# Gate broadcast moved from matmuls to DRAM-scratch DMAs, uniform 97-column statistic groups, and a reordered step schedule

A Trainium2 kernel in raw Bass, reviewed for correctness before it was run.

## The reference

~~~python
import numpy as np
import jax
import jax.numpy as jnp
def _softmax(x, axis=-1):
    return jax.nn.softmax(x, axis=axis)
def _gelu(x):
    return jax.nn.gelu(x, approximate=True)
def _silu(x):
    return jax.nn.silu(x)
def _sigmoid(x):
    return jax.nn.sigmoid(x)
def _layernorm(x, axis=-1, eps=1e-05):
    m = jnp.mean(x, axis=axis, keepdims=True)
    v = jnp.var(x, axis=axis, keepdims=True)
    return (x - m) / jnp.sqrt(v + eps)
def _scatter_add(tgt, idx, src, axis=0):
    return tgt.at[idx].add(src)
def _segment_sum(src, seg, n):
    return jax.ops.segment_sum(src, seg, n)
kernel_name = 'mk_early_fusion_d1_tok_img512_r4_6033d2'
def setup_inputs(seed: int=0):
    np.random.seed(seed)
    _w = jnp.asarray
    def _rec_inputs():
        import jax
        import jax.numpy as jnp
        _rk = jax.random.key(seed)
        x = -0.000147625 + 0.999875 * jax.random.normal(jax.random.fold_in(_rk, 1), (64, 3, 224, 224), jnp.float32)
        txt = 0.00355565 + 0.408319 * jax.random.normal(jax.random.fold_in(_rk, 2), (64, 128, 128), jnp.float32)
        return (x, txt)
    x, txt = _rec_inputs()
    def _L0_tok_setup():
        import jax, jax.numpy as jnp
        import numpy as np
        N_PATCHES = 8
        PATCH = 28
        C = 3
        IN_D = C * PATCH * PATCH
        HID = 128
        SEQ = N_PATCHES * N_PATCHES + 1
        def _positional_embedding(seq_len, dim):
            i = np.arange(seq_len)[:, None].astype(np.float32)
            j = np.arange(dim)[None, :].astype(np.float32)
            ang = i / np.power(100000.0, j / dim)
            pe = np.where(j % 2 == 0, np.sin(ang), np.cos(ang))
            return jnp.asarray(pe, dtype=jnp.float32)
        key = jax.random.key(seed)
        k1, k2, k3, k4 = jax.random.split(key, 4)
        B = 64
        X = jax.random.normal(k1, (B, C, 224, 224), dtype=jnp.float32)
        bound = 1.0 / np.sqrt(IN_D)
        W = jax.random.uniform(k2, (HID, IN_D), minval=-bound, maxval=bound, dtype=jnp.float32)
        b = jax.random.uniform(k3, (HID,), minval=-bound, maxval=bound, dtype=jnp.float32)
        class_token = jax.random.uniform(k4, (1, HID), dtype=jnp.float32)
        pos_embed = _positional_embedding(SEQ, HID)
        return {'X': X, 'W': W, 'b': b, 'class_token': class_token, 'pos_embed': pos_embed}
    _L0_tok_all = _L0_tok_setup()
    _L0_tok_in = {k: v for k, v in _L0_tok_all.items() if k in ('W', 'b', 'class_token', 'pos_embed')}
    del _L0_tok_all
    def _L0_attn_setup():
        import jax, jax.numpy as jnp
        import numpy as np
        NUM_HEADS = 8
        NUM_GROUPS = 32
        EPS = 0.0001
        def group_norm(x, scale, bias):
            b, l, c = x.shape
            xg = x.reshape(b, l, NUM_GROUPS, c // NUM_GROUPS)
            mean = jnp.mean(xg, axis=(1, 3), keepdims=True)
            var = jnp.var(xg, axis=(1, 3), keepdims=True)
            xg = (xg - mean) * jax.lax.rsqrt(var + EPS)
            return xg.reshape(b, l, c) * scale + bias
        key = jax.random.key(seed)
        ks = jax.random.split(key, 6)
        bs, L, C = (4, 256, 128)
        hf = C // NUM_HEADS
        x = jax.random.normal(ks[0], (bs, L, C), dtype=jnp.float32)
        W_qkv = jax.random.normal(ks[1], (C, C * 2), dtype=jnp.float32) * (1.0 / C)
        gn_qkv_scale = jnp.ones((C * 2,), dtype=jnp.float32)
        gn_qkv_bias = jnp.zeros((C * 2,), dtype=jnp.float32)
        rel_emb = jax.random.normal(ks[2], (hf * 2, 2 * L - 1), dtype=jnp.float32) * (1.0 / hf)
        gn_out_scale = jnp.ones((C,), dtype=jnp.float32)
        gn_out_bias = jnp.zeros((C,), dtype=jnp.float32)
        return {'x': x, 'W_qkv': W_qkv, 'gn_qkv_scale': gn_qkv_scale, 'gn_qkv_bias': gn_qkv_bias, 'rel_emb': rel_emb, 'gn_out_scale': gn_out_scale, 'gn_out_bias': gn_out_bias}
    _L0_attn_all = _L0_attn_setup()
    _L0_attn_in = {k: v for k, v in _L0_attn_all.items() if k in ('W_qkv', 'gn_qkv_scale', 'gn_qkv_bias', 'rel_emb', 'gn_out_scale', 'gn_out_bias')}
    del _L0_attn_all
    def _L0_ffn_setup():
        import jax, jax.numpy as jnp
        import numpy as np
        K = 2
        key = jax.random.key(seed)
        ks = jax.random.split(key, 6)
        B, T, d, E, dff = (2, 512, 128, 8, 512)
        x = jax.random.normal(ks[0], (B, T, d), dtype=jnp.float32)
        Wg = jax.random.normal(ks[1], (d, E), dtype=jnp.float32) * 0.02
        W1 = jax.random.normal(ks[2], (E, d, dff), dtype=jnp.float32) * 0.02
        b1 = jnp.zeros((E, dff), dtype=jnp.float32)
        W2 = jax.random.normal(ks[3], (E, dff, d), dtype=jnp.float32) * 0.02
        b2 = jnp.zeros((E, d), dtype=jnp.float32)
        return {'x': x, 'Wg': Wg, 'W1': W1, 'b1': b1, 'W2': W2, 'b2': b2}
    _L0_ffn_all = _L0_ffn_setup()
    _L0_ffn_in = {k: v for k, v in _L0_ffn_all.items() if k in ('Wg', 'W1', 'b1', 'W2', 'b2')}
    del _L0_ffn_all
    return {'x': x, 'txt': txt, 'L0_tok_W': _L0_tok_in['W'], 'L0_tok_b': _L0_tok_in['b'], 'L0_tok_class_token': _L0_tok_in['class_token'], 'L0_tok_pos_embed': _L0_tok_in['pos_embed'], 'L0_attn_W_qkv': _L0_attn_in['W_qkv'], 'L0_attn_gn_qkv_scale': _L0_attn_in['gn_qkv_scale'], 'L0_attn_gn_qkv_bias': _L0_attn_in['gn_qkv_bias'], 'L0_attn_rel_emb': _L0_attn_in['rel_emb'], 'L0_attn_gn_out_scale': _L0_attn_in['gn_out_scale'], 'L0_attn_gn_out_bias': _L0_attn_in['gn_out_bias'], 'L0_ffn_Wg': _L0_ffn_in['Wg'], 'L0_ffn_W1': _L0_ffn_in['W1'], 'L0_ffn_b1': _L0_ffn_in['b1'], 'L0_ffn_W2': _L0_ffn_in['W2'], 'L0_ffn_b2': _L0_ffn_in['b2']}
def reference(x, txt, L0_tok_W, L0_tok_b, L0_tok_class_token, L0_tok_pos_embed, L0_attn_W_qkv, L0_attn_gn_qkv_scale, L0_attn_gn_qkv_bias, L0_attn_rel_emb, L0_attn_gn_out_scale, L0_attn_gn_out_bias, L0_ffn_Wg, L0_ffn_W1, L0_ffn_b1, L0_ffn_W2, L0_ffn_b2):
    import jax
    import jax.numpy as jnp
    def _L0_tok_ref(X, W, b, class_token, pos_embed):
        import jax, jax.numpy as jnp
        import numpy as np
        N_PATCHES = 8
        PATCH = 28
        C = 3
        IN_D = C * PATCH * PATCH
        HID = 128
        SEQ = N_PATCHES * N_PATCHES + 1
        def _positional_embedding(seq_len, dim):
            i = np.arange(seq_len)[:, None].astype(np.float32)
            j = np.arange(dim)[None, :].astype(np.float32)
            ang = i / np.power(100000.0, j / dim)
            pe = np.where(j % 2 == 0, np.sin(ang), np.cos(ang))
            return jnp.asarray(pe, dtype=jnp.float32)
        B = X.shape[0]
        patches = X.reshape(B, C, N_PATCHES, PATCH, N_PATCHES, PATCH)
        patches = patches.transpose(0, 2, 4, 1, 3, 5).reshape(B, N_PATCHES * N_PATCHES, IN_D)
        tokens = jnp.einsum('bpi,hi->bph', patches, W) + b
        cls = jnp.broadcast_to(class_token[None, :, :], (B, 1, HID))
        tokens = jnp.concatenate([cls, tokens], axis=1)
        return tokens * pos_embed[None, :, :]
    def _L0_attn_ref(x, W_qkv, gn_qkv_scale, gn_qkv_bias, rel_emb, gn_out_scale, gn_out_bias):
        import jax, jax.numpy as jnp
        import numpy as np
        NUM_HEADS = 8
        NUM_GROUPS = 32
        EPS = 0.0001
        def group_norm(x, scale, bias):
            b, l, c = x.shape
            xg = x.reshape(b, l, NUM_GROUPS, c // NUM_GROUPS)
            mean = jnp.mean(xg, axis=(1, 3), keepdims=True)
            var = jnp.var(xg, axis=(1, 3), keepdims=True)
            xg = (xg - mean) * jax.lax.rsqrt(var + EPS)
            return xg.reshape(b, l, c) * scale + bias
        bs, L, C = x.shape
        hf = C // NUM_HEADS
        qkv = x @ W_qkv
        qkv = group_norm(qkv, gn_qkv_scale, gn_qkv_bias)
        qkv = qkv.reshape(bs, L, NUM_HEADS, hf * 2).transpose((0, 2, 3, 1))
        q = qkv[:, :, :hf // 2]
        k = qkv[:, :, hf // 2:hf]
        v = qkv[:, :, hf:]
        rel_idx = jnp.arange(L)[:, None] - jnp.arange(L)[None, :] + (L - 1)
        rpe = rel_emb[:, rel_idx]
        rpe_q = rpe[:hf // 2]
        rpe_k = rpe[hf // 2:hf]
        rpe_v = rpe[hf:]
        logits = jnp.einsum('bhdi,bhdj->bhij', q, k) + jnp.einsum('bhdi,dij->bhij', q, rpe_k) + jnp.einsum('bhdi,dij->bhij', k, rpe_q)
        attn = jax.nn.softmax(logits, axis=3).astype(jnp.float32)
        wv = jnp.einsum('bhij,bhdj->bhdi', attn, v)
        wve = jnp.einsum('bhij,dij->bhdi', attn, rpe_v)
        out = (wv + wve).transpose((0, 3, 1, 2)).reshape(bs, L, C)
        return group_norm(out, gn_out_scale, gn_out_bias)
    def _L0_ffn_ref(x, Wg, W1, b1, W2, b2):
        import jax, jax.numpy as jnp
        import numpy as np
        K = 2
        logits = jnp.einsum('btd,de->bte', x, Wg)
        probs = jax.nn.softmax(logits, axis=-1)
        top_p, _top_i = jax.lax.top_k(probs, K)
        top_p = top_p / jnp.sum(top_p, axis=-1, keepdims=True)
        b2_sum = jnp.sum(b2, axis=0)
        out = jnp.zeros_like(x)
        for i in range(K):
            w_in = x * top_p[..., i:i + 1]
            h = jax.nn.gelu(jnp.einsum('btd,edf->ebtf', w_in, W1) + b1[:, None, None, :], approximate=False)
            out = out + jnp.einsum('ebtf,efd->btd', h, W2) + b2_sum
        return out
    h = _L0_tok_ref(x, L0_tok_W, L0_tok_b, L0_tok_class_token, L0_tok_pos_embed)
    h = jnp.concatenate([h, txt], axis=1)
    h = h + _L0_attn_ref(_layernorm(h, axis=-1), L0_attn_W_qkv, L0_attn_gn_qkv_scale, L0_attn_gn_qkv_bias, L0_attn_rel_emb, L0_attn_gn_out_scale, L0_attn_gn_out_bias)
    h = h + _L0_ffn_ref(_layernorm(h, axis=-1), L0_ffn_Wg, L0_ffn_W1, L0_ffn_b1, L0_ffn_W2, L0_ffn_b2)
    return h
_drawn_inputs = setup_inputs
def setup_inputs(seed=0):
    import zlib
    import numpy as np
    out = dict(_drawn_inputs(seed))
    spreads = {'L0_attn_gn_qkv_scale': (1.0, 0.2),
     'L0_attn_gn_qkv_bias': (0.0, 0.1),
     'L0_attn_gn_out_scale': (1.0, 0.2),
     'L0_attn_gn_out_bias': (0.0, 0.1),
     'L0_ffn_b1': (0.0, 0.1),
     'L0_ffn_b2': (0.0, 0.1)}
    factors = {}
    for name, (base, spread) in spreads.items():
        noise = np.random.default_rng([zlib.crc32(name.encode()), seed]).standard_normal(out[name].shape)
        drawn = base * np.exp(spread * noise) if base else spread * noise
        out[name] = jnp.asarray(drawn.astype(out[name].dtype))
    for name, factor in factors.items():
        out[name] = (out[name] * factor).astype(out[name].dtype)
    return out
~~~

## The kernel before

This version passed the check below.

Parts that the change does not touch are left out, as marked.

~~~python
from contextlib import ExitStack
import concourse.bass as bass
from concourse import mybir
F32 = mybir.dt.float32
F32R = mybir.dt.float32r
BF16 = mybir.dt.bfloat16
ACT = mybir.ActivationFunctionType
ALU = mybir.AluOpType
AX = mybir.AxisListType.X
P = 128
B, C_IN, IMG = 64, 3, 224
NP_, PATCH = 8, 28
NPATCH = NP_ * NP_
ROWS = C_IN * PATCH
TXT = 128
L = 1 + NPATCH + TXT
PAIRS = B // 2
T2 = 2 * L
H, HD, DK = 8, 16, 8
BH = 2 * H
OCT = 25
LP = 8 * OCT
RW = 2 * L - 1
GRP = 4
NG = (OCT + GRP - 1) // GRP
JC = [(0, 128), (128, L - 128)]
E, FF = 8, 512
NF = E * FF // P
RING = 8
LAG = 4
SUM_LAG = 2
GT = [(0, 97), (97, 97), (194, 96), (290, 96)]
GO = [0, 97, L, L + 96]
GW = 97
LN_EPS, GN_EPS = 1e-5, 1e-4
NB0 = 4
NT0 = B // NB0
QS0 = PATCH // 4
CO = {}
_at = 0
for _n, _w in (("ident", P), ("ones", P), ("cen", P), ("g8", P), ("g4", P), ("head", 2 * P), ("mask_bh", BH), ("mask_r", 8), ("mask_q", 8), ("place", HD + HD + HD)):
    CO[_n] = (_at, _w)
    _at += _w
NCONST = _at
EARLY = "txt mean1 var1 bc1 proj gmean gvar gaff nqk nv".split()
OUTPUT = "w2t ot otr ocopy".split()
SCHEDULE = (
    "c c vt qs0 am0 qs1 c c qs2 log0 am1 hkeep log1 qs3 log2 am2 txt log3 log4 log5 log6 am3 log7 log8 log9 log10 mean1 log11 log12 c qs4 var1 tr0 c c tr1 inv rel0 tr2 rel1 tr3 bc1 rel2 tr4 rel3 tr5 rel4 tr6 rel5 rel6 proj c pv0 rec0 gmean pv1 rec1 gvar place0 place1 c omean gaff c ovar c c c c c nqk c c oaff c c onorm c oh2 c c mean2 c c nv var2 top c gate c c gate2 c c bcast w2t w2t xin w2t a w2t ot a a otr hres ocopy"
).split()
AHEAD = SCHEDULE.count("a")
assert SCHEDULE.count("c") + AHEAD == NF and SCHEDULE.count("w2t") == LAG and AHEAD <= LAG
FILLS = (OCT + 1) // 2
QS = (0, 5, 10, 15, 20, OCT)
AM = (0, 7, 13, 19, OCT)
LOGS = 4
def piece_of(cuts, i):
    o = min(2 * i + 1, OCT - 1)
    return sum(o >= c for c in cuts[1:])
def is_first(t):
    return isinstance(t, int) and t == 0
def resident(nc, ctx):
    sb = lambda n, s: ctx.enter_context(nc.sbuf_tensor(n, s, F32))
    return dict(
# ... lines 64 to 75 left out
        rv_in=ctx.enter_context(nc.semaphore("rv_in")),
        w2_in=ctx.enter_context(nc.semaphore("w2_in")),
        const_in=ctx.enter_context(nc.semaphore("const_in")))
N_CONST = 16 * (13 + 8)
def patch_embed(nc, a, tok_scratch, R):
    with ExitStack() as ctx:
        sb = lambda n, s, d=F32: ctx.enter_context(nc.sbuf_tensor(n, s, d))
        sem = lambda n: ctx.enter_context(nc.semaphore(n))
# ... lines 84 to 88 left out
        ps = [ctx.enter_context(nc.psum_tensor(f"tok_ps{i}", [P, 512], F32)) for i in range(2)]
# ... lines 90 to 94 left out
        HALF = PATCH // 2
        X_ALL = 16 * C_IN * NB0
        def load(sp, i, slot):
            for b in range(NB0):
                for c in range(C_IN):
                    src = a["x"][bass.ds(i * NB0 + b, 1), c, :, :].rearrange("b (y r) w -> r (b y) w", r=PATCH)
                    dst = xt[c * PATCH:(c + 1) * PATCH, slot, b * NP_ * IMG:(b + 1) * NP_ * IMG]
                    sp.dma_start(dst.rearrange("r (y w) -> r y w", w=IMG), src).then_inc(x_in[slot], 16)
        def steps(slot, s0, s1):
            return xt[:, slot, :].rearrange("p (n s) -> p s n", s=PATCH)[:, s0:s1, :]
# ... lines 105 to 122 left out
        def _(pe):
            pe.wait_ge(w_in, 16)
            with pe.Fori(0, NT0 // 2) as k:
                for slot in range(2):
                    pe.wait_ge(tok_copied, k * 2 + slot + 1)
                    for s in range(PATCH):
                        if s % QS0 == 0:
                            half, part = divmod(s // QS0, 2)
                            pe.wait_ge((act_packed, dve_packed)[half], k * 4 + 2 * slot + part + 1)
                        m = nc.tensor.matmul(ps[slot][:, 0:n], wt[:, s, :], xs[:, slot, s, :], start=(s == 0), stop=(s == PATCH - 1))
                    m.then_inc(x_used, 1)
        @block.scalar
        def _(act):
            vec = R["vec"]
            for dst, src in [(R["con"][:, :], a["consts"]), (R["wq_z"][:, :], a["wq"]), (R["wk_z"][:, :], a["wk"]),
# ... lines 138 to 140 left out
                             (R["b2_s"][:, :], a["b2"])]:
                act.dma_start(dst, src).then_inc(R["const_in"], 16)
            for r in range(8):
                c0 = 126 - r
                act.dma_start(R["rw"][r:P - 7 + r:8, :], a["rel_rev"][:, c0:c0 + RW]).then_inc(R["const_in"], 16)
            def pack(k, slot):
                act.wait_ge(x_used, k * 2 + slot + 1)
# ... lines 148 to 150 left out
            def copy_tokens(k, slot):
                act.wait_ge(x_used, k * 2 + slot + 3)
                act.wait_ge(tok_out[slot], k * 16 + 16)
                nc.scalar.activation(tok[:, slot, :], ps[slot][:, 0:n], ACT.Copy).then_inc(tok_copied, 1)
                act.wait_ge(tok_copied, k * 2 + slot + 3)
                act.dma_start(tok_scratch[:, bass.ds(k * (2 * NB0) + slot * NB0, NB0), :],
# ... lines 157 to 174 left out
            dve.wait_ge(zeroed, 2)
            for slot in range(2):
                dve.sem_inc(tok_out[slot], 16)
            with dve.Fori(0, NT0 // 2) as k:
                for slot in range(2):
                    dve.wait_ge(x_used, k * 2 + slot + 1)
                    dve.wait_ge(x_in[slot], k * X_ALL + X_ALL)
                    for s in (HALF, HALF + QS0):
                        nc.vector.tensor_copy(xs[0:ROWS, slot, s:s + QS0, :], steps(slot, s, s + QS0)).then_inc(dve_packed, 1)
def fused_block(nc, txt, w1, tok_scratch, u_scratch, r_scratch, out, R):
    with ExitStack() as ctx:
        sb = lambda n, s, d=F32: ctx.enter_context(nc.sbuf_tensor(n, s, d))
        sem = lambda n: ctx.enter_context(nc.semaphore(n))
        con, wq_z, wk_z, wv_s, vec, pos_s, wg_s, b1_s, b2_s, rv, w2_s, rw = (
            R[n] for n in "con wq_z wk_z wv_s vec pos_s wg_s b1_s b2_s rv w2_s rw".split())
        K = {n: con[:, a:a + w] for n, (a, w) in CO.items()}
        ident, ones, g8, g4 = K["ident"], K["ones"], K["g8"], K["g4"]
        b2x2 = sb("b2x2", [P, 1])
        half = sb("half", [P, 3])
# ... lines 194 to 212 left out
        inv = sb("inv", [P, OCT, 8])
        lp = sb("lp", [P, OCT, L])
        pr = [sb(f"probs{c}", [P, OCT, BH, 8]) for c in range(2)]
        v_pad = [sb(f"v_pad{b}", [P, 2, H, 32]) for b in range(2)]
        top8 = sb("top8", [P, 4, 8])
        dl = sb("dl", [P, 8])
        wait_slot = sb("wait_slot", [P, 4])
        ep = sb("ep", [P, 8])
        r_bc = sb("r_bc", [P, T2])
        rs1, rs2 = sb("rs1", [P, 4]), sb("rs2", [P, 4])
        x_hi = sb("x_hi", [P, T2], F32R)
        x_lo = sb("x_lo", [P, T2], F32R)
        ratio = sb("ratio", [P, T2])
        hres = sb("hres", [P, T2])
        gelu1 = sb("gelu1", [P, RING, T2])
        gelu2 = sb("gelu2", [P, RING, T2])
        o_s = sb("o_s", [P, 4, P])
        wm = lp[:, :, 0:P].rearrange("p o (b r) -> p o b r", r=8)
        w1_st = [x[:, :, :, :].rearrange("p a b c -> p (a b c)")[:, 0:4 * FF] for x in pr]
        bank = [ctx.enter_context(nc.psum_tensor(f"bank{i}", [P, 512], F32)) for i in range(8)]
        zb, yb, lg, pv, misc = bank[0:2], bank[2], bank[3:5], bank[5:7], bank[7]
        lt = bank[3:7]
        LN = {"1": (misc, e1, e2, rs1), "2": (pv[0], t1, t2, rs2)}
        names = """w1_in w1_hi_ready w1_split setup_dve setup_pool setup_act tok_in txt_t h_ready qk_ready v_ready
            bn mv_ready gmean gspread gvar gve grstd affine_part affine norm q_spread a_spread a_masked u_out r_out log_ready max_done log_done
            vt v_copied tr_ready tr0_copied tr1_copied wm_done pv_done pv_ready inv_part inv_ready rec_done o_part obn omv omean ospread ovar ove orstd oaff_part oaffine
            onorm h2_ready logits top_done dl_ready e_ready e1_ready gap_ready p1_part p1_ready bcast_ready
            xp_done ffn_in xh_done gtmp otmp rel_ready z_ready z2_done g_done hres_done h_kept hs_done w2_done ot_ready o_t os_ready out_done""".split()
        S = {n: sem(n) for n in names}
        for n in ("const_in", "rv_in", "w2_in"):
            S[n] = R[n]
        for k in ("1", "2"):
            for n in ("mean", "delta", "square", "var", "vareps", "rstd", "rstd_bc", "x"):
                S[n + k] = sem(n + k)
        GS, GB, OS, OB, BT, CL = vec[:, 0:4], vec[:, 4:8], vec[:, 8:9], vec[:, 9:10], vec[:, 10:11], vec[:, 11:12]
        V2 = lambda t: t[:, 0:T2]
# ... lines 249 to 277 left out
            turn(attend, mlp, end, PAIRS - 1, None, None)
        def ring_wait(eng, sem_, f, n):
            eng.wait_ge(sem_, n * NF + f + 1)
        @block.sync
        def _(sp):
            def tokens(t, spread_free=lambda: None):
                sp.dma_start(tok[:, :, :], tok_scratch[:, bass.ds(t * 2, 2), :]).then_inc(S["tok_in"], 16)
                spread_free()
                sp.dma_start(txt_s[:, :, :], txt[bass.ds(t * 2, 2), :, :].rearrange("b t c -> t b c")).then_inc(S["tok_in"], 16)
            def repeat_rstd(t):
                sp.wait_ge(S["rstd1"], t + 1)
                for k, (a, b) in enumerate(zip(GO, GO[1:] + [T2])):
                    sp.dma_start(r_scratch[a:b].unsqueeze(1), rs1[0:b - a, k:k + 1]).then_inc(S["r_out"], 16)
                sp.wait_ge(S["r_out"], t * 64 + 64)
                sp.dma_start(r_bc[:, :], r_scratch[0:T2].unsqueeze(0).broadcast_to([P, T2])).then_inc(S["rstd_bc1"], 16)
            def spread(t):
                repeat_rstd(t)
                sp.wait_ge(S["norm"], t * 4 + 2)
                for src, x in enumerate((k_f, q_f)):
                    sp.dma_start(u_scratch[src, :, :, :].rearrange("d b i -> b d i"), x[:, :]).then_inc(S["u_out"], 16)
                sp.wait_ge(S["u_out"], t * 32 + 32)
                sp.dma_start(a_rep[:, :, :], u_scratch[:, :, :, :].rearrange("s d b i -> (s d) (b i)").unsqueeze(1)
                             .broadcast_to([2 * DK, 8, BH * LP])).then_inc(S["a_spread"], 16)
            def store(n):
                sp.wait_ge(S["os_ready"], n * 2 + 4)
                for k, (a, w) in enumerate(GT):
                    sp.dma_start(out[bass.ds(n * T2 + a, w), :], o_s[0:w, k, :]).then_inc(S["out_done"], 16)
            tokens(0)
            for piece in range(2):
                sp.dma_start(w1_st[piece].rearrange("d (e f) -> d e f", f=FF),
                             w1[4 * piece:4 * piece + 4, :, :].rearrange("e d f -> d e f")).then_inc(S["w1_in"], 16)
            for t in range(2):
                sp.wait_ge(S["h_ready"], t * 2 + 2)
                tokens(t + 1, lambda: sp.wait_ge(S["log_ready"], t * FILLS) if t else None)
                spread(t)
            with sp.Fori(0, PAIRS - 3) as n:
                sp.wait_ge(S["h_ready"], n * 2 + 6)
                tokens(n + 3, lambda: sp.wait_ge(S["log_ready"], n * FILLS + 2 * FILLS))
                spread(n + 2)
                store(n)
            sp.wait_ge(S["log_ready"], (PAIRS - 1) * FILLS)
            spread(PAIRS - 1)
            store(PAIRS - 3)
            store(PAIRS - 2)
            store(PAIRS - 1)
            sp.wait_ge(S["out_done"], 64 * PAIRS + 64)
        @block.tensor
        def _(pe):
            mm = nc.tensor.matmul
            def w2_step(f, n):
                if f == 0:
                    pe.wait_ge(S["os_ready"], n * 2 + 2)
                    pe.wait_ge(S["w2_in"], 16)
                pe.wait_ge(S["hs_done"], n * NF + f + 1 + RING)
                mm(yb[:, 0:T2], w2_s[:, f, :], gelu1[:, f % RING, :], start=(f == 0), stop=(f == NF - 1)).then_inc(S["w2_done"], 1)
            def mlp(f, n):
                if f == 0:
# ... lines 335 to 341 left out
                if f == 0:
                    pe.wait_ge(S["ffn_in"], n * 2 + 2)
                mm(z, w1_hi[:, w], x_lo[:, :], start=False, stop=True).then_inc(S["z_ready"], 1)
                if f >= LAG:
                    w2_step(f - LAG, n)
# ... lines 347 to 354 left out
            def mean_of(k, t):
                pe.wait_ge(S["h_ready" if k == "1" else "h2_ready"], t * 2 + 2)
                src = h[:, :, :].rearrange("p b l -> p (b l)") if k == "1" else h2[:, :]
                mm(LN[k][0][:, 0:T2], ones if k == "1" else K["cen"], src, start=True, stop=True).then_inc(S["mean" + k], 1)
            def var_of(k, t):
                ps, _, sq, _ = LN[k]
                pe.wait_ge(S["square" + k], t + 1)
                for i, a in enumerate(GO):
                    m = mm(ps[0:GW, i:i + 1], sq[:, a:a + GW], ones[:, 0:1], start=True, stop=True)
                m.then_inc(S["var" + k], 1)
                if k == "2":
                    for i, a in enumerate(GO):
                        m = mm(pv[1][0:GW, 8 * i:8 * i + 8], t1[:, a:a + GW], wg_s[:, :], start=True, stop=True)
                    m.then_inc(S["logits"], 1)
            def broadcast(ps, cols):
                for i, a in enumerate(GO):
                    m = mm(ps[:, a:a + GW], cols[0:GW, i:i + 1].broadcast_to([GW, P]), ident[0:GW, 0:GW],
                           start=True, stop=True)
                return m
            def transpose_v(t):
                pe.wait_ge(S["norm"], t * 4 + 4)
                for b in range(2):
                    for c, (j0, jn) in enumerate(JC):
                        i = nc.tensor.transpose(misc[0:jn, (2 * b + c) * P:(2 * b + c + 1) * P],
                                                e2[:, b * L + j0:b * L + j0 + jn], ident)
                i.then_inc(S["vt"], 1)
            def attend(s, t):
                if s == "txt":
# ... lines 383 to 392 left out
                elif s == "proj":
# ... lines 394 to 398 left out
                    i.then_inc(S["qk_ready"], 1)
                    mm(lg[0][:, 0:T2], wv_s[:, :], V2(e2), start=True, stop=True).then_inc(S["v_ready"], 1)
                elif s == "gmean":
                    pe.wait_ge(S["mv_ready"], t * 4 + 4)
                    mm(lg[1][:, 0:4], g8, mv[:, :, 0], start=True, stop=True).then_inc(S["gmean"], 1)
                elif s == "gvar":
                    pe.wait_ge(S["gspread"], t + 1)
                    mm(lg[1][:, 0:4], g8, gst[:, 3, :], start=True, stop=True).then_inc(S["gvar"], 1)
                elif s == "vt":
                    transpose_v(t)
                elif s[:3] == "log":
                    i = int(s[3:])
                    if i == 0 or piece_of(QS, i) > piece_of(QS, i - 1):
                        pe.wait_ge(S["q_spread"], t * (len(QS) - 1) + piece_of(QS, i) + 1)
                    if i == 0 or piece_of(AM, i) > piece_of(AM, i - 1):
                        pe.wait_ge(S["a_masked"], t * (len(AM) - 1) + piece_of(AM, i) + 1)
                    if i >= LOGS:
                        pe.wait_ge(S["log_done"], t * FILLS + i - LOGS + 1)
                    for k in range(2 if 2 * i + 1 < OCT else 1):
                        o = 2 * i + k
                        dst = lt[(i + 2) % LOGS][:, k * 256:k * 256 + L]
                        mm(dst, q_bd[:, o, :, :], k_f[:, 0:L], start=True, stop=False)
                        m = mm(dst, a_bd[:, o, :, :], rw[:, 192 - 8 * o:192 - 8 * o + L], start=False, stop=True)
                    m.then_inc(S["log_ready"], 1)
                elif s[:2] == "tr":
                    g = int(s[2])
                    octs = range(g * GRP, min(OCT, (g + 1) * GRP))
                    for c, (j0, jn) in enumerate(JC):
                        if g == 0:
                            pe.wait_ge(S["log_done"], t * FILLS + FILLS - 2 + c)
                        else:
                            pe.wait_ge(S[f"tr{c}_copied"], t * NG + g)
# ... lines 431 to 449 left out
                elif s[:3] == "rel":
# ... lines 451 to 455 left out
                    if g == 0:
                        pe.wait_ge(S["log_done"], t * FILLS + FILLS)
                    elif g >= 2:
                        pe.wait_ge(S["wm_done"], t * NG + g - 1)
# ... lines 460 to 473 left out
                                   wm[:, :, H * b + hh, :], start=False, stop=(e == 1), skip_group_check=True,
                                   tile_position=(0, 32 * j))
                    m.then_inc(S["pv_ready"], 1)
                elif s == "omean":
                    pe.wait_ge(S["omv"], t * 2 + 2)
                    mm(pv[0][:, 0:2], g4, mv_o[:, :, 0], start=True, stop=True).then_inc(S["omean"], 1)
                elif s == "ovar":
                    pe.wait_ge(S["ospread"], t + 1)
                    mm(pv[0][:, 0:2], g4, gst_o[:, 3, 0:2], start=True, stop=True).then_inc(S["ovar"], 1)
                elif s == "bcast":
                    pe.wait_ge(S["p1_ready"], t + 1)
                    broadcast(pv[1], ep[:, 4:8])
                    broadcast(pv[0], ep[:, 0:4]).then_inc(S["bcast_ready"], 1)
            pe.wait_ge(S["const_in"], N_CONST)
            pe.wait_ge(S["setup_dve"], 7)
            turns(pe, attend, mlp, end, lambda: pe.wait_ge(S["w1_split"], 2))
        @block.vector
        def _(dve):
            v = nc.vector
            def carry_wait(k):
                v.memset(wait_slot[:, k:k + 1], 0.0)
            def mlp(f, n):
                dve.wait_ge(S["z_ready"], n * NF + f + 1)
                ring_wait(dve, S["hs_done"], f, n)
                v.tensor_tensor(gelu2[:, f % RING, :], zb[f % 2][:, 0:T2], ratio[:, :], ALU.mult).then_inc(S["z2_done"], 1)
            def end(s, n, _f):
                if s == "ot":
                    dve.wait_ge(S["w2_done"], n * NF + NF + RING)
                    dve.wait_ge(S["hres_done"], n + 1)
                    v.tensor_tensor(hres[:, :], yb[:, 0:T2], hres[:, :], ALU.add).then_inc(S["ot_ready"], 1)
                elif s == "ocopy":
                    dve.wait_ge(S["o_t"], n + 1)
                    dve.wait_ge(S["out_done"], n * 64 + 64)
                    v.tensor_copy(o_s[0:GW, 0:2, :], yb[0:GW, 0:2 * P].rearrange("p (k c) -> p k c", k=2)).then_inc(S["os_ready"], 1)
                    v.tensor_copy(o_s[0:96, 2:4, :], yb[0:96, 2 * P:4 * P].rearrange("p (k c) -> p k c", k=2)).then_inc(S["os_ready"], 1)
            def layernorm(s, k, t):
                src = h[:, :, :].rearrange("p b l -> p (b l)") if k == "1" else h2[:, :]
                ps, delta, sq, rs = LN[k]
                if s == "mean":
                    dve.wait_ge(S["mean" + k], t + 1)
                    if k == "1":
                        v.tensor_tensor(V2(delta), src, ps[:, 0:T2], ALU.subtract).then_inc(S["delta" + k], 1)
                    else:
                        v.tensor_copy(V2(delta), ps[:, 0:T2]).then_inc(S["delta" + k], 1)
                    dve.wait_ge(S["delta" + k], t + 1)
                    v.tensor_tensor(V2(sq), V2(delta), V2(delta), ALU.mult).then_inc(S["square" + k], 1)
                elif s == "var":
                    dve.wait_ge(S["var" + k], t + 1)
                    v.tensor_scalar(rs[0:GW, 0:4], ps[0:GW, 0:4], LN_EPS, None, ALU.add).then_inc(S["vareps" + k], 1)
                else:
                    dve.wait_ge(S["rstd_bc" + k], t * 16 + 16)
                    v.tensor_tensor(V2(sq), V2(delta), r_bc[:, :], ALU.mult).then_inc(S["x" + k], 1)
            def group_spread(m, stats, gs, psum, ready, tmp, done, t):
                gm, dm, d2, spread = (gs[:, i, 0:m] for i in range(4))
                dve.wait_ge(ready, t + 1)
                v.tensor_copy(gm, psum)
                v.tensor_tensor(dm, stats[:, 0:m, 0], psum, ALU.subtract).then_inc(tmp, 1)
                dve.wait_ge(tmp, t * 2 + 1)
                v.tensor_tensor(d2, dm, dm, ALU.mult).then_inc(tmp, 1)
                dve.wait_ge(tmp, t * 2 + 2)
                v.tensor_tensor(spread, d2, stats[:, 0:m, 1], ALU.add).then_inc(done, 1)
            def group_affine(m, gs, rstd, part, done, scale, bias, t):
                gm, _, d2, _, rs, sc, bi = (gs[:, i, 0:m] for i in range(7))
                dve.wait_ge(rstd, t + 1)
                v.tensor_tensor(sc, scale, rs, ALU.mult).then_inc(part, 1)
                dve.wait_ge(part, t * 2 + 1)
                v.tensor_tensor(d2, gm, sc, ALU.mult).then_inc(part, 1)
                dve.wait_ge(part, t * 2 + 2)
                v.tensor_tensor(bi, bias, d2, ALU.subtract).then_inc(done, 1)
            def inverse_out(b, t):
                dve.wait_ge(S["pv_done"], t * 2 + b + 1)
                v.tensor_copy(t2[:, b * LP:b * LP + L], pv[b][:, 256:256 + L]).then_inc(S["rec_done"], 1)
            def attend(s, t):
                if s == "txt":
# ... lines 548 to 550 left out
                    v.scalar_tensor_tensor(out=h[:, :, 1:1 + NPATCH], in0=tok[:, :, :], scalar=BT,
                                           in1=pos_s[:, 1:].unsqueeze(1).broadcast_to([P, 2, NPATCH]),
                                           op0=ALU.add, op1=ALU.mult).then_inc(S["h_ready"], 1)
                    dve.wait_ge(S["txt_t"], t + 1)
                    v.tensor_copy(h[:, :, 1 + NPATCH:], misc[:, 0:2 * P].rearrange("p (b l) -> p b l", b=2)).then_inc(S["h_ready"], 1)
# ... lines 556 to 561 left out
                elif s == "proj":
                    dve.wait_ge(S["qk_ready"], t + 1)
                    v.bn_stats(st[:, 0, :], misc[:, 0:L]).then_inc(S["bn"], 1)
                    v.bn_stats(st[:, 1, :], misc[:, 256:256 + L]).then_inc(S["bn"], 1)
                    dve.wait_ge(S["v_ready"], t + 1)
                    for b in range(2):
                        v.bn_stats(st[:, 2 + b, :], lg[0][:, b * L:(b + 1) * L]).then_inc(S["bn"], 1)
                    dve.wait_ge(S["bn"], t * 4 + 4)
                    carry_wait(0)
                    for k in range(4):
                        v.bn_aggr(mv[:, k, :], st[:, k, :]).then_inc(S["mv_ready"], 1)
                elif s == "gmean":
                    group_spread(4, mv, gst, lg[1][:, 0:4], S["gmean"], S["gtmp"], S["gspread"], t)
                elif s == "gvar":
                    dve.wait_ge(S["gvar"], t + 1)
                    v.tensor_scalar(gst[:, 4, :], lg[1][:, 0:4], GN_EPS, None, ALU.add).then_inc(S["gve"], 1)
                elif s == "gaff":
# ... lines 579 to 599 left out
                elif s == "inv":
# ... lines 601 to 603 left out
                    v.tensor_tensor(inv[:, :, :], sm[:, 1, 0:OCT].unsqueeze(2).broadcast_to([P, OCT, 8]),
                                    K["mask_q"].unsqueeze(1).broadcast_to([P, OCT, 8]), ALU.mult).then_inc(S["inv_ready"], 1)
                elif s in ("rec0", "rec1"):
                    inverse_out(int(s[3]), t)
                elif s[:3] == "rel":
# ... lines 609 to 611 left out
                    v.tensor_tensor(wm[:, g * GRP:g * GRP + w, :, :],
                                    pv[g % 2][:, 0:w * P].rearrange("p (o b r) -> p o b r", o=w, r=8),
                                    K["mask_r"].unsqueeze(1).unsqueeze(1).broadcast_to([P, w, BH, 8]),
                                    ALU.mult).then_inc(S["wm_done"], 1)
                elif s in ("place0", "place1"):
                    b = int(s[5])
                    bs = slice(b * LP, b * LP + L)
                    dve.wait_ge(S["pv_ready"], t * 2 + b + 1)
                    dve.wait_ge(S["rec_done"], t * 2 + b + 1)
                    v.tensor_tensor(t1[:, bs], pv[b][:, 0:L], t2[:, bs], ALU.mult).then_inc(S["o_part"], 1)
                    dve.wait_ge(S["o_part"], t * 2 + b + 1)
                    v.bn_stats(st_o[:, b, :], t1[:, bs]).then_inc(S["obn"], 1)
                    dve.wait_ge(S["obn"], t * 2 + b + 1)
                    carry_wait(1 + b)
# ... lines 626 to 628 left out
                elif s == "ovar":
                    dve.wait_ge(S["ovar"], t + 1)
                    v.tensor_scalar(gst_o[:, 4, 0:2], pv[0][:, 0:2], GN_EPS, None, ALU.add).then_inc(S["ove"], 1)
                elif s == "oaff":
                    group_affine(2, gst_o, S["orstd"], S["oaff_part"], S["oaffine"],
                                 OS.broadcast_to([P, 2]), OB.broadcast_to([P, 2]), t)
                elif s == "oh2":
                    for b in range(2):
                        dve.wait_ge(S["onorm"], t * 2 + b + 1)
                        bs = slice(b * L, (b + 1) * L)
                        v.tensor_tensor(h2[:, bs], h2[:, bs], t2[:, b * LP:b * LP + L], ALU.add).then_inc(S["h2_ready"], 1)
                elif s == "top":
                    dve.wait_ge(S["logits"], t + 1)
                    carry_wait(3)
                    for k in range(4):
                        v.max(top8[0:GW, k, :], pv[1][0:GW, 8 * k:8 * k + 8]).then_inc(S["top_done"], 1)
                    dve.wait_ge(S["top_done"], t * 4 + 4)
                    v.tensor_tensor(dl[0:GW, 0:4], top8[0:GW, :, 1], top8[0:GW, :, 0], ALU.subtract).then_inc(S["gap_ready"], 1)
                elif s == "gate":
                    dve.wait_ge(S["gap_ready"], t + 1)
                    dve.wait_ge(S["rstd2"], t + 1)
                    v.tensor_tensor(dl[0:GW, 0:4], dl[0:GW, 0:4], rs2[0:GW, 0:4], ALU.mult).then_inc(S["dl_ready"], 1)
                elif s == "gate2":
                    dve.wait_ge(S["e_ready"], t + 1)
                    v.tensor_tensor(dl[0:GW, 4:8], ep[0:GW, 0:4], half[0:GW, 2:3].broadcast_to([GW, 4]), ALU.add).then_inc(S["e1_ready"], 1)
                    dve.wait_ge(S["e1_ready"], t + 1)
                    v.reciprocal(ep[0:GW, 4:8], dl[0:GW, 4:8]).then_inc(S["p1_part"], 1)
                    dve.wait_ge(S["p1_part"], t + 1)
                    v.tensor_tensor(ep[0:GW, 4:8], ep[0:GW, 4:8], rs2[0:GW, 0:4], ALU.mult).then_inc(S["p1_ready"], 1)
                elif s == "bcast":
                    dve.wait_ge(S["bcast_ready"], t + 1)
                    v.tensor_tensor(V2(t2), V2(t1), pv[1][:, 0:T2], ALU.mult).then_inc(S["xp_done"], 1)
                elif s == "xin":
                    if not is_first(t):
                        dve.wait_ge(S["z2_done"], t * NF)
                    v.tensor_copy(ratio[:, :], pv[0][:, 0:T2]).then_inc(S["ffn_in"], 1)
                    dve.wait_ge(S["xh_done"], t + 1)
                    v.tensor_tensor(x_lo[:, :], V2(t2), x_hi[:, :].bitcast(F32), ALU.subtract).then_inc(S["ffn_in"], 1)
                elif s == "hres":
                    if not is_first(t):
                        dve.wait_ge(S["o_t"], t)
                    v.tensor_tensor(hres[:, :], h2[:, :], b2x2[:, :].broadcast_to([P, T2]), ALU.add).then_inc(S["hres_done"], 1)
            z = S["setup_dve"]
            v.memset(q_f[:, :], 0.0); v.memset(k_f[:, :], 0.0).then_inc(z, 2)
            v.memset(half[:, 0:1], -0.5).then_inc(z, 1)
            v.memset(half[:, 2:3], 1.0)
            v.memset(half[:, 1:2], 2.718281828459045).then_inc(z, 1)
            v.memset(v_pad[0][:, :, :, :], 0.0); v.memset(v_pad[1][:, :, :, :], 0.0).then_inc(z, 1)
            dve.wait_ge(S["const_in"], N_CONST)
            for b in range(2):
                v.tensor_tensor(h[:, b, 0:1], CL, pos_s[:, 0:1], ALU.mult)
            v.tensor_reduce(b2x2[:, :], b2_s[:, :], AX, ALU.add).then_inc(z, 1)
            dve.wait_ge(z, 6)
            v.tensor_scalar(b2x2[:, :], b2x2[:, :], 2.0, None, ALU.mult).then_inc(z, 1)
            dve.sem_inc(S["out_done"], 64)
            dve.sem_inc(S["os_ready"], 2)
# ... lines 685 to 693 left out
        def _(act):
            a = nc.scalar.activation
            def mlp(f, n):
                act.wait_ge(S["z2_done"], n * NF + f + 1)
                ring_wait(act, S["w2_done"], f, n)
                a(gelu1[:, f % RING, :], zb[f % 2][:, 0:T2], ACT.Gelu, bias=b1_s[:, f:f + 1]).then_inc(S["g_done"], 1)
                a(gelu2[:, f % RING, :], gelu2[:, f % RING, :], ACT.Gelu, bias=b1_s[:, f:f + 1]).then_inc(S["g_done"], 1)
            def copy_v(t):
                act.wait_ge(S["vt"], t + 1)
                if not is_first(t):
                    act.wait_ge(S["pv_done"], t * 2)
# ... lines 705 to 710 left out
            def attend(s, t):
                sc, bi = gst[:, 5, :], gst[:, 6, :]
                if s == "nqk":
                    act.wait_ge(S["affine"], t + 1)
                    for k, dst in enumerate((q_f, k_f)):
                        a(dst[:, 0:L], misc[:, 256 * k:256 * k + L], ACT.Identity,
                          bias=bi[:, k:k + 1], scale=sc[:, k:k + 1]).then_inc(S["norm"], 1)
                elif s == "nv":
                    for b in range(2):
                        a(e2[:, b * L:(b + 1) * L], lg[0][:, b * L:(b + 1) * L], ACT.Identity,
                          bias=bi[:, 2 + b:3 + b], scale=sc[:, 2 + b:3 + b]).then_inc(S["norm"], 1)
                elif s == "vt":
                    copy_v(t)
# ... lines 724 to 744 left out
                elif s == "onorm":
                    act.wait_ge(S["oaffine"], t + 1)
                    for b in range(2):
                        bs = slice(b * LP, b * LP + L)
                        a(t2[:, bs], t1[:, bs], ACT.Identity, bias=gst_o[:, 6, b:b + 1], scale=gst_o[:, 5, b:b + 1]).then_inc(S["onorm"], 1)
                elif s == "xin":
                    act.wait_ge(S["xp_done"], t + 1)
                    a(x_hi[:, :], V2(t2), ACT.Copy).then_inc(S["xh_done"], 1)
            act.wait_ge(S["setup_dve"], 5)
            act.wait_ge(S["const_in"], N_CONST)
# ... lines 755 to 759 left out
        def _(pool):
# ... lines 761 to 767 left out
            def end(s, n, f):
                if s == "w2t" and f >= NF - SUM_LAG:
                    gelu_sum(f, n)
            def rsqrt(x, ready, done, t):
                pool.wait_ge(ready, t + 1)
                g.tensor_tensor(x, x, half[0:x.shape[0], 0:1].broadcast_to(list(x.shape)), ALU.pow).then_inc(done, 1)
            def attend(s, t):
                if s in ("var1", "var2"):
# ... lines 776 to 780 left out
                elif s[:2] == "qs":
                    o0, o1 = QS[int(s[2]):int(s[2]) + 2]
                    if s == "qs0":
                        pool.wait_ge(S["norm"], t * 4 + 2)
                        if not is_first(t):
                            pool.wait_ge(S["log_ready"], t * FILLS)
                    g.tensor_tensor(q_bd[:, o0:o1, :, :],
                                    q_f[:, 8 * o0:8 * o1].rearrange("p (o r) -> p o r", r=8).unsqueeze(2).broadcast_to([P, o1 - o0, BH, 8]),
                                    K["mask_bh"].unsqueeze(1).unsqueeze(3).broadcast_to([P, o1 - o0, BH, 8]), ALU.mult).then_inc(S["q_spread"], 1)
                elif s == "gate":
                    pool.wait_ge(S["dl_ready"], t + 1)
                    g.tensor_tensor(ep[0:GW, 0:4], half[0:GW, 1:2].broadcast_to([GW, 4]), dl[0:GW, 0:4], ALU.pow).then_inc(S["e_ready"], 1)
            pool.wait_ge(S["setup_dve"], 5)
            pool.wait_ge(S["const_in"], N_CONST)
            turns(pool, attend, mlp, end)
def build(nc, a, out):
    tok_scratch = nc.dram_tensor("tok_scratch", (P, B, NPATCH), F32, kind="Internal").ap()
    u_scratch = nc.dram_tensor("u_scratch", (2, DK, BH, LP), F32, kind="Internal").ap()
    r_scratch = nc.dram_tensor("r_scratch", (T2 + 2,), F32, kind="Internal").ap()
    with ExitStack() as ctx:
        R = resident(nc, ctx)
        patch_embed(nc, a, tok_scratch, R)
        fused_block(nc, a["txt"], a["w1"], tok_scratch, u_scratch, r_scratch, out.rearrange("b l c -> (b l) c"), R)
def shape_constants(np):
    c = np.zeros((P, NCONST), np.float32)
    p = np.arange(P)
    def put(name, value):
        a, w = CO[name]
        c[:, a:a + w] = value
    put("ident", np.eye(P))
    put("ones", 1.0 / P)
    put("head", (p[:, None, None] // 8 == 8 * np.arange(2)[None, :, None] + p[None, None] // HD).reshape(P, -1))
# ... lines 813 to 822 left out
def kernel(**inputs):
# ... lines 824 to 848 left out
    aps = {k[3:]: nc.dram_tensor(k, v.shape, mybir.dt.from_np(v.dtype), kind="ExternalInput").ap() for k, v in arrays.items()}
    out = nc.dram_tensor("out", (B, L, P), F32, kind="ExternalOutput").ap()
# ... lines 851 to 853 left out
~~~

## The change

The change takes the per-token gate broadcast off the tensor engine. The two gate columns in `ep` are written to a DRAM scratch row and read back replicated over all partitions into `g_bc`, the way the first layernorm's rstd already travels. The four token groups become uniform, `GO = [0, GW, 2*GW, 3*GW]`, so one helper can lay columns out as a 388-long row; the columns of `e1`, `e2`, `t1` and `t2` from `T2` on are zeroed at setup. The schedule is reordered to hide the DMA round trips, with `nv` moved behind `gate2`.

~~~diff
--- before.py
+++ after.py
@@ -29,10 +29,10 @@
 RING = 8
 LAG = 4
 SUM_LAG = 2
 GT = [(0, 97), (97, 97), (194, 96), (290, 96)]
-GO = [0, 97, L, L + 96]
 GW = 97
+GO = [0, GW, 2 * GW, 3 * GW]
 LN_EPS, GN_EPS = 1e-5, 1e-4
 NB0 = 4
 NT0 = B // NB0
 QS0 = PATCH // 4
@@ -44,9 +44,9 @@
 NCONST = _at
 EARLY = "txt mean1 var1 bc1 proj gmean gvar gaff nqk nv".split()
 OUTPUT = "w2t ot otr ocopy".split()
 SCHEDULE = (
-    "c c vt qs0 am0 qs1 c c qs2 log0 am1 hkeep log1 qs3 log2 am2 txt log3 log4 log5 log6 am3 log7 log8 log9 log10 mean1 log11 log12 c qs4 var1 tr0 c c tr1 inv rel0 tr2 rel1 tr3 bc1 rel2 tr4 rel3 tr5 rel4 tr6 rel5 rel6 proj c pv0 rec0 gmean pv1 rec1 gvar place0 place1 c omean gaff c ovar c c c c c nqk c c oaff c c onorm c oh2 c c mean2 c c nv var2 top c gate c c gate2 c c bcast w2t w2t xin w2t a w2t ot a a otr hres ocopy"
+    "c c am0 vt hkeep qs0 qs1 c qs2 c qs3 log0 am1 qs4 log1 log2 txt am2 log3 log4 am3 log5 log6 log7 log8 log9 log10 mean1 log11 var1 log12 tr0 c bc1 inv tr1 rel0 c tr2 rel1 tr3 rel2 tr4 rel3 tr5 rel4 tr6 rel5 rel6 c proj pv0 gmean rec0 pv1 rec1 gvar place0 c place1 c omean c gaff ovar c c c c c nqk c c oaff c c onorm c oh2 c c mean2 c c var2 top c gate c c gate2 nv c c bcast w2t w2t xin w2t a w2t ot a a otr hres ocopy"
 ).split()
 AHEAD = SCHEDULE.count("a")
 assert SCHEDULE.count("c") + AHEAD == NF and SCHEDULE.count("w2t") == LAG and AHEAD <= LAG
 FILLS = (OCT + 1) // 2
@@ -180,9 +180,9 @@
                     dve.wait_ge(x_used, k * 2 + slot + 1)
                     dve.wait_ge(x_in[slot], k * X_ALL + X_ALL)
                     for s in (HALF, HALF + QS0):
                         nc.vector.tensor_copy(xs[0:ROWS, slot, s:s + QS0, :], steps(slot, s, s + QS0)).then_inc(dve_packed, 1)
-def fused_block(nc, txt, w1, tok_scratch, u_scratch, r_scratch, out, R):
+def fused_block(nc, txt, w1, tok_scratch, u_scratch, g_scratch, out, R):
     with ExitStack() as ctx:
         sb = lambda n, s, d=F32: ctx.enter_context(nc.sbuf_tensor(n, s, d))
         sem = lambda n: ctx.enter_context(nc.semaphore(n))
         con, wq_z, wk_z, wv_s, vec, pos_s, wg_s, b1_s, b2_s, rv, w2_s, rw = (
@@ -218,8 +218,9 @@
         dl = sb("dl", [P, 8])
         wait_slot = sb("wait_slot", [P, 4])
         ep = sb("ep", [P, 8])
         r_bc = sb("r_bc", [P, T2])
+        g_bc = sb("g_bc", [P, 2, T2])
         rs1, rs2 = sb("rs1", [P, 4]), sb("rs2", [P, 4])
         x_hi = sb("x_hi", [P, T2], F32R)
         x_lo = sb("x_lo", [P, T2], F32R)
         ratio = sb("ratio", [P, T2])
@@ -233,11 +234,11 @@
         zb, yb, lg, pv, misc = bank[0:2], bank[2], bank[3:5], bank[5:7], bank[7]
         lt = bank[3:7]
         LN = {"1": (misc, e1, e2, rs1), "2": (pv[0], t1, t2, rs2)}
         names = """w1_in w1_hi_ready w1_split setup_dve setup_pool setup_act tok_in txt_t h_ready qk_ready v_ready
-            bn mv_ready gmean gspread gvar gve grstd affine_part affine norm q_spread a_spread a_masked u_out r_out log_ready max_done log_done
+            bn mv_ready gmean gspread gvar gve grstd affine_part affine norm q_spread a_spread a_masked u_out log_ready max_done log_done
             vt v_copied tr_ready tr0_copied tr1_copied wm_done pv_done pv_ready inv_part inv_ready rec_done o_part obn omv omean ospread ovar ove orstd oaff_part oaffine
-            onorm h2_ready logits top_done dl_ready e_ready e1_ready gap_ready p1_part p1_ready bcast_ready
+            onorm h2_ready logits top_done dl_ready e_ready e1_ready gap_ready p1_part p1_ready r_out e_out p1_out p1_bc e_bc
             xp_done ffn_in xh_done gtmp otmp rel_ready z_ready z2_done g_done hres_done h_kept hs_done w2_done ot_ready o_t os_ready out_done""".split()
         S = {n: sem(n) for n in names}
         for n in ("const_in", "rv_in", "w2_in"):
             S[n] = R[n]
@@ -283,14 +284,29 @@
             def tokens(t, spread_free=lambda: None):
                 sp.dma_start(tok[:, :, :], tok_scratch[:, bass.ds(t * 2, 2), :]).then_inc(S["tok_in"], 16)
                 spread_free()
                 sp.dma_start(txt_s[:, :, :], txt[bass.ds(t * 2, 2), :, :].rearrange("b t c -> t b c")).then_inc(S["tok_in"], 16)
+            def columns_out(row, cols, c0, done):
+                for k in range(4):
+                    sp.dma_start(row[k * GW:k * GW + GW].unsqueeze(1), cols[0:GW, c0 + k:c0 + k + 1]).then_inc(done, 16)
+            def repeat(dst, row, done):
+                sp.dma_start(dst, row[0:T2].unsqueeze(0).broadcast_to([P, T2])).then_inc(done, 16)
             def repeat_rstd(t):
                 sp.wait_ge(S["rstd1"], t + 1)
-                for k, (a, b) in enumerate(zip(GO, GO[1:] + [T2])):
-                    sp.dma_start(r_scratch[a:b].unsqueeze(1), rs1[0:b - a, k:k + 1]).then_inc(S["r_out"], 16)
+                columns_out(g_scratch[2, :], rs1, 0, S["r_out"])
                 sp.wait_ge(S["r_out"], t * 64 + 64)
-                sp.dma_start(r_bc[:, :], r_scratch[0:T2].unsqueeze(0).broadcast_to([P, T2])).then_inc(S["rstd_bc1"], 16)
+                repeat(r_bc[:, :], g_scratch[2, :], S["rstd_bc1"])
+            def repeat_gates(t):
+                sp.wait_ge(S["e_ready"], t + 1)
+                columns_out(g_scratch[0, :], ep, 0, S["e_out"])
+                sp.wait_ge(S["p1_ready"], t + 1)
+                columns_out(g_scratch[1, :], ep, 4, S["p1_out"])
+                if not is_first(t):
+                    sp.wait_ge(S["ffn_in"], t * 2)
+                sp.wait_ge(S["p1_out"], t * 64 + 64)
+                repeat(g_bc[:, 1, :], g_scratch[1, :], S["p1_bc"])
+                sp.wait_ge(S["e_out"], t * 64 + 64)
+                repeat(g_bc[:, 0, :], g_scratch[0, :], S["e_bc"])
             def spread(t):
                 repeat_rstd(t)
                 sp.wait_ge(S["norm"], t * 4 + 2)
                 for src, x in enumerate((k_f, q_f)):
@@ -309,16 +325,20 @@
             for t in range(2):
                 sp.wait_ge(S["h_ready"], t * 2 + 2)
                 tokens(t + 1, lambda: sp.wait_ge(S["log_ready"], t * FILLS) if t else None)
                 spread(t)
+            repeat_gates(0)
             with sp.Fori(0, PAIRS - 3) as n:
                 sp.wait_ge(S["h_ready"], n * 2 + 6)
                 tokens(n + 3, lambda: sp.wait_ge(S["log_ready"], n * FILLS + 2 * FILLS))
                 spread(n + 2)
+                repeat_gates(n + 1)
                 store(n)
             sp.wait_ge(S["log_ready"], (PAIRS - 1) * FILLS)
             spread(PAIRS - 1)
+            repeat_gates(PAIRS - 2)
             store(PAIRS - 3)
+            repeat_gates(PAIRS - 1)
             store(PAIRS - 2)
             store(PAIRS - 1)
             sp.wait_ge(S["out_done"], 64 * PAIRS + 64)
         @block.tensor
@@ -365,13 +385,8 @@
                 if k == "2":
                     for i, a in enumerate(GO):
                         m = mm(pv[1][0:GW, 8 * i:8 * i + 8], t1[:, a:a + GW], wg_s[:, :], start=True, stop=True)
                     m.then_inc(S["logits"], 1)
-            def broadcast(ps, cols):
-                for i, a in enumerate(GO):
-                    m = mm(ps[:, a:a + GW], cols[0:GW, i:i + 1].broadcast_to([GW, P]), ident[0:GW, 0:GW],
-                           start=True, stop=True)
-                return m
             def transpose_v(t):
                 pe.wait_ge(S["norm"], t * 4 + 4)
                 for b in range(2):
                     for c, (j0, jn) in enumerate(JC):
@@ -479,12 +494,8 @@
                     mm(pv[0][:, 0:2], g4, mv_o[:, :, 0], start=True, stop=True).then_inc(S["omean"], 1)
                 elif s == "ovar":
                     pe.wait_ge(S["ospread"], t + 1)
                     mm(pv[0][:, 0:2], g4, gst_o[:, 3, 0:2], start=True, stop=True).then_inc(S["ovar"], 1)
-                elif s == "bcast":
-                    pe.wait_ge(S["p1_ready"], t + 1)
-                    broadcast(pv[1], ep[:, 4:8])
-                    broadcast(pv[0], ep[:, 0:4]).then_inc(S["bcast_ready"], 1)
             pe.wait_ge(S["const_in"], N_CONST)
             pe.wait_ge(S["setup_dve"], 7)
             turns(pe, attend, mlp, end, lambda: pe.wait_ge(S["w1_split"], 2))
         @block.vector
@@ -515,9 +526,9 @@
                         v.tensor_tensor(V2(delta), src, ps[:, 0:T2], ALU.subtract).then_inc(S["delta" + k], 1)
                     else:
                         v.tensor_copy(V2(delta), ps[:, 0:T2]).then_inc(S["delta" + k], 1)
                     dve.wait_ge(S["delta" + k], t + 1)
-                    v.tensor_tensor(V2(sq), V2(delta), V2(delta), ALU.mult).then_inc(S["square" + k], 1)
+                    v.tensor_tensor(sq[:, 0:4 * GW], delta[:, 0:4 * GW], delta[:, 0:4 * GW], ALU.mult).then_inc(S["square" + k], 1)
                 elif s == "var":
                     dve.wait_ge(S["var" + k], t + 1)
                     v.tensor_scalar(rs[0:GW, 0:4], ps[0:GW, 0:4], LN_EPS, None, ALU.add).then_inc(S["vareps" + k], 1)
                 else:
@@ -655,14 +666,15 @@
                     v.reciprocal(ep[0:GW, 4:8], dl[0:GW, 4:8]).then_inc(S["p1_part"], 1)
                     dve.wait_ge(S["p1_part"], t + 1)
                     v.tensor_tensor(ep[0:GW, 4:8], ep[0:GW, 4:8], rs2[0:GW, 0:4], ALU.mult).then_inc(S["p1_ready"], 1)
                 elif s == "bcast":
-                    dve.wait_ge(S["bcast_ready"], t + 1)
-                    v.tensor_tensor(V2(t2), V2(t1), pv[1][:, 0:T2], ALU.mult).then_inc(S["xp_done"], 1)
+                    dve.wait_ge(S["p1_bc"], t * 16 + 16)
+                    v.tensor_tensor(V2(t2), V2(t1), g_bc[:, 1, :], ALU.mult).then_inc(S["xp_done"], 1)
                 elif s == "xin":
                     if not is_first(t):
                         dve.wait_ge(S["z2_done"], t * NF)
-                    v.tensor_copy(ratio[:, :], pv[0][:, 0:T2]).then_inc(S["ffn_in"], 1)
+                    dve.wait_ge(S["e_bc"], t * 16 + 16)
+                    v.tensor_tensor(ratio[:, :], g_bc[:, 0, :], half[:, 2:3].broadcast_to([P, T2]), ALU.mult).then_inc(S["ffn_in"], 1)
                     dve.wait_ge(S["xh_done"], t + 1)
                     v.tensor_tensor(x_lo[:, :], V2(t2), x_hi[:, :].bitcast(F32), ALU.subtract).then_inc(S["ffn_in"], 1)
                 elif s == "hres":
                     if not is_first(t):
@@ -671,8 +683,10 @@
             z = S["setup_dve"]
             v.memset(q_f[:, :], 0.0); v.memset(k_f[:, :], 0.0).then_inc(z, 2)
             v.memset(half[:, 0:1], -0.5).then_inc(z, 1)
             v.memset(half[:, 2:3], 1.0)
+            for x in (e1, e2, t1, t2):
+                v.memset(x[:, T2:], 0.0)
             v.memset(half[:, 1:2], 2.718281828459045).then_inc(z, 1)
             v.memset(v_pad[0][:, :, :, :], 0.0); v.memset(v_pad[1][:, :, :, :], 0.0).then_inc(z, 1)
             dve.wait_ge(S["const_in"], N_CONST)
             for b in range(2):
@@ -795,13 +809,13 @@
             turns(pool, attend, mlp, end)
 def build(nc, a, out):
     tok_scratch = nc.dram_tensor("tok_scratch", (P, B, NPATCH), F32, kind="Internal").ap()
     u_scratch = nc.dram_tensor("u_scratch", (2, DK, BH, LP), F32, kind="Internal").ap()
-    r_scratch = nc.dram_tensor("r_scratch", (T2 + 2,), F32, kind="Internal").ap()
+    g_scratch = nc.dram_tensor("g_scratch", (3, 4 * GW), F32, kind="Internal").ap()
     with ExitStack() as ctx:
         R = resident(nc, ctx)
         patch_embed(nc, a, tok_scratch, R)
-        fused_block(nc, a["txt"], a["w1"], tok_scratch, u_scratch, r_scratch, out.rearrange("b l c -> (b l) c"), R)
+        fused_block(nc, a["txt"], a["w1"], tok_scratch, u_scratch, g_scratch, out.rearrange("b l c -> (b l) c"), R)
 def shape_constants(np):
     c = np.zeros((P, NCONST), np.float32)
     p = np.arange(P)
     def put(name, value):
~~~

## The check

The check is the build for the chip, then a run in the instruction-level simulator with its race detector on. The run must end, and the outputs must be finite and agree with the reference within bounds. The ways it can end:

A. it passes
B. a data race: two accesses to the same memory (SBUF, PSUM or DRAM) that nothing orders, a PSUM bank conflict among them
C. a semaphore race: a wait that different increments can meet, or an increment or clear that is not ordered with a wait and can change what the wait sees
D. deadlock or hang: instructions wait on each other for ever, whether the build finds the cycle, the simulator stops, or the run times out
E. NaN or inf turns up in an output or on the way
F. wrong values: finite, but they differ from the reference by more than the check allows
G. a read of memory that was never written or still holds another tile's data, or an access out of bounds
H. the build refuses the kernel: no space, an operand or instruction that the hardware rules do not allow, or a check of the builder such as low-precision accumulation
I. the chip stops the program with an error

## The review, before the run

**Padding columns.** Groups now cover 4*97 = 388 columns, while T2 = 386.
- `e1`: columns 386–387 come only from the setup memset. It precedes the memset that brings `z` to 4, and the Vector engine later waits `dve.wait_ge(z, 6)`. The square then writes `e2[:, 0:388]`, so var = 0 + 1e-5 and the power is finite.
- `t1`: `place1` writes columns 200–392 before `mean2`, so the pad holds finite attention outputs.
- Pad rows stay finite through `top`, `gate` and `gate2`. `repeat` reads only `row[0:T2]`, so they are dropped.
- `t1` and `t2` reach at least 393 columns. The `e1`/`e2` allocation is not shown, but `V2(e2)` slicing implies extra width.

**`g_scratch`.** Each row gets four writes of 97, so it is fully written. Token k*97+r matches `GO`. Rows 0, 1 and 2 are disjoint. Row 0 for t+1 is written after `e_ready` t+2, which follows the Vector engine's gate(t+1), and that follows its `e_bc` wait in xin(t). Row 1 follows through `p1_bc` and row 2 through `rstd_bc1`.

**`ep`.** The Pool engine rewrites columns 0:4 only after `dl_ready` of the next pair, which is behind `e_out` → SP → `e_bc` → Vector. Columns 4:8 follow likewise through `p1_out` and `p1_bc`. While the first DMAs read columns 0:4, `gate2` writes only 4:8.

**`g_bc`.** SP waits `ffn_in, t * 2` before overwriting. xin makes two increments per pair, and both `g_bc` reads precede the second.

**Counts.** `e_out`, `p1_out` and `r_out` gain 64 per pair and are waited at t*64+64. `p1_bc` and `e_bc` gain 16. Gates are issued for 0, then 1..PAIRS-3 in the loop, then PAIRS-2 and PAIRS-1, each once.

**Loss of `bcast_ready`.** It also ordered the tensor engine before the Vector and Scalar engines.
- `x_hi`/`x_lo`: all 29 `c` steps (f = 3..31) precede `bcast`. The Vector engine's `mlp(31)` waits `z_ready` at n*32+32, so the old operands have been read.
- `t2`: overwritten in `bcast` after `top` waited `logits`, which follows the variance matmuls.
- `pv[0]`, `pv[1]`: last read in `var2` and `top`. The tensor engine next writes them in log0/log1, after step f=0 waited `ffn_in, n * 2 + 2`.

**Deadlock.** SP runs spread(n+2), repeat_gates(n+1), store(n). spread(n+2) needs log12, var1 and nqk of turn n+1, all before gate. store(n) needs ocopy(n), at the end of that turn. `bc1` now comes earlier, but still after log12, which SP's `log_ready` wait requires.

**Schedule.** The `c` count is 29 and `a` is 3, total 32.
- All `qs` pieces precede log2. log3, log6 and log9 need am1, am2 and am3, which come earlier.
- tr g still precedes rel g, so the `wm` alias of `lp` is safe.
- `nv` is later, but bank 3 stays untouched until log2, after `vt` waited `norm, t * 4 + 4`.
- `hkeep` now precedes log0 and its handler is hidden. If it runs on the Scalar engine, the first `c` (f=3) waits a `z2_done` issued after the previous `hres`, so `h2` is ordered even without an explicit wait. On the Vector engine it would need a wait or an explicit drain between `hres` and `hkeep`. The visible Pool code leaves little room for it there, where an implicit order would be weaker.

**Space.** `g_bc` adds 3088 bytes per partition. The Trainium skill's SBUF page gives about 208 KiB usable, and a rough count of the visible buffers in `fused_block` is near 86 KiB, with others left out. There are about 100 semaphores against the 256 on the core, of which some are reserved.

**Numerics.** The multiplication by 1.0 is exact, and the gates travel as fp32.

The least trusted place is the moved `hkeep`, followed by SBUF space.

A 0.87, B 0.04, C 0.01, D 0.03, E 0.01, F 0.01, G 0.01, H 0.02, I 0.00

Forecast: A.

## The result

The version passed the check.

## An earlier try

An earlier version of this change produced NaN or inf:

~~~text
NonfiniteError: rs2 has 1 nan elements, 0.25773195876288657%
~~~

From that version to this one:

~~~diff
--- before.py
+++ after.py
@@ -521,19 +521,19 @@
                 src = h[:, :, :].rearrange("p b l -> p (b l)") if k == "1" else h2[:, :]
                 ps, delta, sq, rs = LN[k]
                 if s == "mean":
                     dve.wait_ge(S["mean" + k], t + 1)
                     if k == "1":
                         v.tensor_tensor(V2(delta), src, ps[:, 0:T2], ALU.subtract).then_inc(S["delta" + k], 1)
                     else:
                         v.tensor_copy(V2(delta), ps[:, 0:T2]).then_inc(S["delta" + k], 1)
                     dve.wait_ge(S["delta" + k], t + 1)
-                    v.tensor_tensor(V2(sq), V2(delta), V2(delta), ALU.mult).then_inc(S["square" + k], 1)
+                    v.tensor_tensor(sq[:, 0:4 * GW], delta[:, 0:4 * GW], delta[:, 0:4 * GW], ALU.mult).then_inc(S["square" + k], 1)
                 elif s == "var":
                     dve.wait_ge(S["var" + k], t + 1)
                     v.tensor_scalar(rs[0:GW, 0:4], ps[0:GW, 0:4], LN_EPS, None, ALU.add).then_inc(S["vareps" + k], 1)
                 else:
                     dve.wait_ge(S["rstd_bc" + k], t * 16 + 16)
                     v.tensor_tensor(V2(sq), V2(delta), r_bc[:, :], ALU.mult).then_inc(S["x" + k], 1)
             def group_spread(m, stats, gs, psum, ready, tmp, done, t):
                 gm, dm, d2, spread = (gs[:, i, 0:m] for i in range(4))
                 dve.wait_ge(ready, t + 1)
~~~

## Why

The narrowest margin is in the two pad columns. `GO = [0, GW, 2 * GW, 3 * GW]` makes the four groups cover 4 × 97 = 388 columns, and T2 = 386. The last group starts at 291, so columns 386 and 387 become rows 95 and 96 of column 3 in `rs2`.

For layernorm 1 the pads are simple. `v.memset(x[:, T2:], 0.0)` zeroes them in `e1` and `e2`. The widened square writes 0 × 0 into the pads of `e2`, and the other visible writers of both stop at 386. Their variance is 0, and `LN_EPS` keeps the power finite.

For layernorm 2 the setup memset does not last. `delta` is `t1` and `sq` is `t2`, and both are attention buffers before that. `place1` writes `t1[:, bs]` and `onorm` writes `t2[:, bs]` with `bs` = 200 to 392, so both pads are overwritten in every pair.

The line that keeps `rs2` finite is `v.tensor_tensor(sq[:, 0:4 * GW], delta[:, 0:4 * GW], delta[:, 0:4 * GW], ALU.mult)`. It puts squares of finite values into the pads of `t2`. A mean of squares is not negative, so adding 1e-5 gives a positive base for the power −0.5.

The earlier try decides this. Its only difference was `v.tensor_tensor(V2(sq), V2(delta), V2(delta), ALU.mult)`, which stops at 386. The pads of `t2` then still held the signed normalised outputs from `onorm`. The variance matmul took their plain mean over partitions, and a mean below −1e-5 makes the power NaN. The message fits: "rs2 has 1 nan elements, 0.25773195876288657%" is 1 of 388, so one of two pads. That try already had the setup memset, so zeroing was not enough. By the code the NaN would not have reached the output, since `repeat` reads `row[0:T2]`; not run.

**DRAM round trip.** Each `columns_out` raises its semaphore by 64. `sp.wait_ge(S["p1_out"], t * 64 + 64)` is the sum of every increment issued so far, so it passes only when all four writes have landed. A wait at 48 more than the previous total could let the read-back start with part of the writes still open; not run.

**Order on SP.** `repeat_gates(n + 1)` stands before `store(n)`, and the tail keeps that order. With the two exchanged, SP would stand at `os_ready` with the gate DMAs behind it. Vector would stand at `bcast`, with `ocopy`, the schedule's last word, behind it. SP would then wait for `ocopy`, and Vector for `p1_bc`. This is not run, and it rests on the turn helper, which is left out above.

**Reuse of `g_bc`.** `sp.wait_ge(S["ffn_in"], t * 2)` covers both increments of each earlier `xin`. `p1_ready` of pair t also comes after `xin` of pair t−1 in Vector's program, so that wait is not the only ordering.

**Dropped `bcast_ready`.** `logits` orders the tensor engine's reads of `t1` and `t2` before `bcast` writes `t2`. The `z_ready` waits in the preceding `c` steps order its reads of `x_hi` and `x_lo`.

The evidence does not show which pair gave the NaN. Nor does it test any of the other orderings alone: the passing run shows that they held together in the simulator. The handler of the moved `hkeep` is left out, so what orders it cannot be seen; the clean race detector shows only that no race was found there.

## On a chip

The Trainium skill's DMA page says that only the full completion count means the data has landed; by the code, the gate read-back waits for that count, so the new DRAM path keeps the rule. Whether these small transfers stay hidden behind compute on a chip is open, since nothing shown times them.

## The review in hindsight

The forecast was right. The steps that decided it were tracing the pad columns to the dropped ends of the scratch rows, counting the scratch semaphores, and finding substitutes for `bcast_ready`.

There is a real flaw, at the place that mattered most. For layernorm 2 the review said only that "the pad holds finite attention outputs" and that "Pad rows stay finite through `top`, `gate` and `gate2`". Finite is not enough for a power of −0.5; the base must also be positive. The review cited the widened square for `e2` alone and never for `t2`, where it carries the weight.

The earlier try also had finite pads, and it gave NaN because they were signed. Following `t2` from `onorm`, which writes columns 200 to 392, to the variance matmul, which reads 291 to 387, would have shown that the width of the square is the guard.

"The least trusted place is the moved `hkeep`" therefore pointed away from the narrowest margin. The worries about `hkeep` and SBUF space are closed by the pass.

## What to carry to other kernels

When a change rounds groups up so that a read passes the end of the real data, list every writer of the pad columns over the whole loop. A memset at setup holds only as long as no later step writes other values there, and in the earlier try later steps did. Check that the pad values are valid for the next operation as well as finite: a variance needs pad values whose mean is not negative, such as squares, before epsilon is added and the power of −0.5 is taken. Expect the check to report a NaN in an intermediate even where the code never carries it to the output.
